# A change to a kernel

A Trainium2 kernel in raw Bass. Each change is traced through the code before it is run; then its result is given, and at the end why.

## The inputs

The reference program's inputs, by name, type and shape:

~~~text
L0_attn_a_x: float32 [2, 1024, 128]
L0_attn_a_time_maa_x: float32 [1, 1, 128]
L0_attn_a_time_maa_w: float32 [1, 1, 128]
L0_attn_a_time_maa_k: float32 [1, 1, 128]
L0_attn_a_time_maa_v: float32 [1, 1, 128]
L0_attn_a_time_maa_r: float32 [1, 1, 128]
L0_attn_a_maa_w1: float32 [128, 128]
L0_attn_a_maa_w2: float32 [4, 32, 128]
L0_attn_a_decay_w1: float32 [128, 64]
L0_attn_a_decay_w2: float32 [64, 128]
L0_attn_a_time_decay: float32 [1, 1, 128]
L0_attn_a_time_faaaa: float32 [1, 16, 1, 1, 8]
L0_attn_a_Wr: float32 [128, 128]
L0_attn_a_Wk: float32 [128, 128]
L0_attn_a_Wv: float32 [128, 128]
L0_attn_a_Wo: float32 [128, 128]
L0_attn_a_ln_g: float32 [128]
L0_attn_a_ln_b: float32 [128]
L0_attn_b_w_qkv: float32 [3072, 128]
L0_attn_b_w_out: float32 [128, 1024]
L0_attn_b_b_out: float32 [128]
L0_ffn_gate_w: float32 [128, 32]
L0_ffn_shared_gate_w: float32 [128, 256]
L0_ffn_shared_up_w: float32 [128, 256]
L0_ffn_shared_down_w: float32 [256, 128]
L0_ffn_routed_gate_w: float32 [32, 128, 256]
L0_ffn_routed_up_w: float32 [32, 128, 256]
L0_ffn_routed_down_w: float32 [32, 256, 128]
~~~

## The kernel

This version passes the check below. Parts that the changes do not touch are left out, as marked.

~~~python
from contextlib import ExitStack
from dataclasses import dataclass
import concourse.bass as bass
from concourse import mybir
F32 = mybir.dt.float32
BF16 = mybir.dt.bfloat16
I32 = mybir.dt.int32
U32 = mybir.dt.uint32
ALU = mybir.AluOpType
ACT = mybir.ActivationFunctionType
AX = mybir.AxisListType.X
P = 128
C = 128
BATCH = 2
SEQ = 1024
TOK = BATCH * SEQ
TILES = TOK // P
CHUNK = 512
CT = CHUNK // P
STEPS = TOK // CHUNK
# ... lines 21 to 24 left out
HEADS_A = 16
N_A = C // HEADS_A
# ... lines 27 to 30 left out
PAIRS = HEADS_B * D_B // P
# ... lines 32 to 34 left out
EXPERTS = 32
INNER = 256
WROW = 2 * INNER + INNER // P * C
SLOT_ROWS = 32
SLOTS = 96
SIDE = P // SLOT_ROWS
# ... lines 41 to 43 left out
HALF_TILES = TILES // 2
TABLE = EXPERTS * HALF_TILES
WARM_FIRST, WARM_BETWEEN = 2, 1
assert SLOTS >= TOK // SLOT_ROWS + EXPERTS - 1 and RUNS % 8 == 0
CONST = {}
# ... lines 49 to 67 left out
def hybrid_block(nc, w, out):
    with ExitStack() as ctx:
        def sb(name, shape, dt=F32):
# ... lines 71 to 73 left out
        psum = ctx.enter_context(nc.psum_tensor("psum", [P, 8 * 512], F32))
        bank = [psum[:, i * 512:i * 512 + 512] for i in range(8)]
# ... lines 76 to 80 left out
        shared_up = sb("shared_up", [P, 2 * INNER])
        shared_down = sb("shared_down", [P, INNER // P * C])
        zeros = sb("zeros", [P, C])
        place_col = sb("place_col", [P, 2])
# ... lines 85 to 90 left out
        stat = sb("stat", [P, 4 * CT])
        arena = sb("arena", [P, ARENA])
        used = [0]
        def carve(n):
            at = used[0]
# ... lines 96 to 98 left out
        def constant(name):
            at, width = CONST[name]
            return const[:, at:at + width]
        ident = constant("ident")
# ... lines 103 to 110 left out
        dve_chain, act_chain, pool_chain = sem("dve_chain"), sem("act_chain"), sem("pool_chain")
# ... lines 112 to 117 left out
        def norm_first(dve, chain, src, centred, square):
# ... lines 119 to 122 left out
            dve.tensor_scalar(var, var, 1.0 / C, EPS, ALU.mult, ALU.add).then_inc(ln_var, 1)
# ... lines 124 to 130 left out
        def norm_power(pool, n, var=var, rstd=rstd):
            pool.wait_ge(ln_var, n + 1)
            pool.tensor_tensor(rstd, var, constant("half")[:, 0:CT], ALU.pow).then_inc(ln_rstd, 1)
# ... lines 134 to 173 left out
        def a_pe(pe):
# ... lines 175 to 208 left out
            def project(c, n):
# ... lines 210 to 216 left out
                if c > 0:
                    pe.wait_ge(s["kv"], N_A * (c - 1) + HALF + n + 1)
                pe.matmul(WIDE[n][:, :], weights, a_x[c % 2][:, 1:CHUNK + 1], start=True, stop=False)
                pe.matmul(WIDE[n][:, :], weights, a_t[(2, 1, 3)[n]], start=False, stop=True).then_inc(s["proj"], 1)
            def spread_rows(c, q):
# ... lines 222 to 227 left out
                else:
                    pe.wait_ge(s["kv"], N_A * c + HALF)
# ... lines 230 to 235 left out
            def pick(c, q):
                pe.wait_ge(s["g"], N_A * c + HALF * q + HALF)
# ... lines 238 to 243 left out
            def add_diagonal(c):
                pe.wait_ge(s["dv"], c + 1)
                pe.matmul(YB[:, :], ident, a_diag, start=False, stop=False).then_inc(s["dvacc"], 1)
# ... lines 247 to 263 left out
            def project_y(c):
                pe.wait_ge(s["yn_copied"], c + 1)
                pe.wait_ge(s["diag"], min(c + 2, STEPS))
                after(pe, s["added"], c)
                if c == 0:
                    pe.wait_ge(loaded_turned, TURNED_LOADS * 16)
                for t in range(CT):
                    i = pe.matmul(OB[:, t * C:t * C + C], a_ynt[:, t * P:t * P + P], wo_turned, start=True, stop=True)
                i.then_inc(s["o"], 1)
            def warm(columns, times=1):
                for _ in range(times):
# ... lines 275 to 278 left out
            pe.matmul(OB[:, 0:1], constant("head_ones"), t_decay, start=True, stop=True).then_inc(s["decay_in"], 1)
# ... lines 280 to 284 left out
            for q in range(2):
                i = pe.transpose(DECAYS[:, q * P:q * P + P], a_spread[:, q * P:q * P + P], ident)
# ... lines 287 to 299 left out
            def keep_busy(c, n):
                after(pe, s["y"], c)
                for _ in range(n):
                    pe.matmul(YB[:, :], ident, wrkvo, start=True, stop=True)
            def keep_busy_last(n):
                pe.wait_ge(s["kv"], N_A * STEPS)
                for _ in range(n):
                    pe.matmul(WIDE[2][:, :], ident, wrkvo, start=True, stop=True)
            for c in range(STEPS + 1):
# ... lines 309 to 319 left out
                if back:
                    pick(c - 1, 1)
                if next_:
                    mix_out(c + 1)
                if back:
# ... lines 325 to 336 stand in the diff
                    decay_hidden(c + 1)
                    decay_out(c + 1)
                    project(c + 1, 0)
                else:
                    if now:
# ... lines 342 to 353 left out
                    project(c + 1, 2)
                if later_:
                    mix_in(c + 2)
                if c == STEPS - 1:
                    pe.wait_ge(s["kv"], N_A * c + HALF + 1)
# ... lines 359 to 364 stand in the diff
                    project_y(c - 1)
        def a_act(act):
            chain = Chain(act, act_chain)
            def norm_x(c):
                act.wait_ge(s["shift"], c + 1)
                after(act, s["xt"], c)
# ... lines 371 to 400 left out
            def decay(c):
                act.wait_ge(s["decay_exp"], c + 1)
                after(act, s["state"], N_A * c)
                act.activation(DECAYS[:, :], a_d, ACT.Exp, scale=-1.0).then_inc(s["d"], 1)
            def projected(c, n):
# ... lines 406 to 410 left out
                elif n == 1:
                    after(act, s["kv"], N_A * (c - 1))
                else:
                    after(act, s["g"], N_A * (c - 1))
# ... lines 415 to 445 left out
            def decay_constant():
                act.wait_ge(s["decay_in"], 1)
                act.activation(a_decay[:, 0:1], OB[:, 0:1], ACT.Copy, scale=1.0 / N_A).then_inc(s["decay_mean"], 1)
# ... lines 449 to 452 left out
            def heads_and_rows():
                act.activation(a_heads.rearrange("p (m h) -> p m h", h=HEADS_A),
                               heads.unsqueeze(1).to_broadcast([P, N_A, HEADS_A]), ACT.Copy, scale=faaaa)
                act.wait_ge(s["rows_in"], 1)
                act.activation(a_rows, DECAYS[:, 0:2 * P], ACT.Copy).then_inc(s["rows"], 1)
            def masks_in():
                act.wait_ge(loaded_later, LATER_LOADS * 16)
                act.wait_ge(masks, 1)
                for n, name in enumerate(("mask_causal", "mask_block")):
                    for j in range(4):
                        rows, at = slice(32 * j, 32 * j + 32), 64 * n + j % 2 * 32
                        act.activation(mask_bf[rows, at:at + 32], constant(name)[rows, :], ACT.Copy)
                for j in range(2):
                    part = slice(64 * j, 64 * j + 64)
                    i = act.activation(pair_bf[part, :].rearrange("p (a b) -> p a b", a=2),
                                       ident[part, part].unsqueeze(1).to_broadcast([64, 2, 64]), ACT.Copy)
                i.then_inc(masks, 1)
            act.wait_ge(zero_row, 1)
            act.activation(stat[:, 0:1], zeros[:, 0:1], ACT.Tanh)
# ... lines 472 to 491 left out
            for c in range(STEPS + 1):
                now, next_, later_, back = c < STEPS, c + 1 < STEPS, c + 2 < STEPS, 1 <= c
                if now:
                    decay(c)
                if later_:
                    copy_x(c + 2)
                if c == STEPS:
                    front_copy(act, 0, 1)
# ... lines 500 to 507 stand in the diff
                    decay_log(c + 1)
                if c == STEPS - 1:
                    copy_diagonal(c)
                if c + 3 < STEPS:
                    norm_x(c + 3)
                if c == STEPS - 1:
                    front_norm(act, 0, 0)
                if next_:
# ... lines 516 to 531 stand in the diff
                if later_:
                    mix(c + 2)
                if c == 1:
# ... lines 535 to 540 stand in the diff
                pool.tensor_tensor(a_rstd[which][c], a_stats[which][c][:, 1:2 * CT:2], constant("half")[:, 0:CT], ALU.pow)\
                    .then_inc(s[("rstd", "rstd_y")[which]], 1)
            def difference(c):
                pool.wait_ge(s["xs"], c + 1)
                after(pool, s["tw"], 2 * c)
                after(pool, s["tv"], 2 * c)
                x = a_x[c % 2]
                pool.tensor_tensor(a_xx, x[:, 0:CHUNK], x[:, 1:CHUNK + 1], ALU.subtract).then_inc(s["xx"], 1)
            def mixed(c, f):
                pool.wait_ge(s["shifted"], 2 * c + f - 1)
                pool.wait_ge(s["xx"], c + 1)
                pool.tensor_tensor(a_t[f], a_t[f], a_xx, ALU.mult).then_inc(s["tv"], 1)
            def products(c):
                pool.wait_ge(s["rkv"], 3 * c + 3)
                after(pool, s["diag_in"], c)
                pool.tensor_tensor(a_ruk, a_r[c % 2], a_k[c % 2], ALU.mult).then_inc(s["ruk"], 1)
            def weigh(c, m):
                pool.wait_ge(s["state"], N_A * c + m + 1)
                after(pool, s["picked"], 2 * c + (m >= HALF))
                pool.tensor_tensor(a_g[m % HALF], a_r[c % 2], a_state[:, m, 0:CHUNK], ALU.mult).then_inc(s["g"], 1)
            def diagonal(c):
                pool.wait_ge(s["diag"], c + 1)
                pool.tensor_tensor(a_diag, a_diag, a_v[c % 2], ALU.mult).then_inc(s["dv"], 1)
# ... lines 564 to 572 left out
            power(0, 2, 3)
            power(0, 3, 4)
            difference(1)
            pool.wait_ge(loaded_later, LATER_LOADS * 16)
            pool.tensor_copy(later_bf, constant("later")).then_inc(zero_row, 1)
            pool.memset(mask_bf, -1e30).then_inc(masks, 1)
# ... lines 579 to 586 stand in the diff
                    weigh(c, 1)
                if c == STEPS - 1:
                    front_power(pool, 0, 0)
                if next_:
                    mixed(c + 1, 2)
                    mixed(c + 1, 3)
# ... lines 593 to 598 left out
                if c == STEPS - 1:
                    front_power(pool, 0, 1)
                if now:
# ... lines 602 to 604 left out
                    for m in range(HALF + 2, N_A):
# ... lines 606 to 608 left out
        def a_dve(dve):
            chain = Chain(dve, dve_chain)
            def statistics(which, c):
                src = x_tok[:, c * CHUNK:c * CHUNK + CHUNK] if which == 0 else XT_BANK
                if which:
                    dve.wait_ge(s["yt"], c + 1)
                for t in range(CT):
                    i = dve.bn_stats(a_bn[:, 6 * t:6 * t + 6], src[:, t * C:t * C + C])
                chain(i)
                for t in range(CT):
                    i = dve.bn_aggr(a_stats[which][c][:, 2 * t:2 * t + 2], a_bn[:, 6 * t:6 * t + 6])
                chain(i)
                var = a_stats[which][c][:, 1:2 * CT:2]
                dve.tensor_scalar(var, var, EPS, None, ALU.add).then_inc(s[("var", "var_y")[which]], 1)
            def shift(which, c, seen):
                dve.wait_ge(s[("rstd", "rstd_y")[which]], seen)
                dve.scalar_tensor_tensor(a_shift[which][c], a_stats[which][c][:, 0:2 * CT:2], -1.0, a_rstd[which][c],
                                         ALU.mult, ALU.mult).then_inc(s[("shift", "shift_y")[which]], 1)
            def mixed(c, f):
# ... lines 628 to 630 left out
                dve.scalar_tensor_tensor(a_t[f], WIDE[f][:, :], (maa_w, maa_k)[f], a_xx, ALU.add, ALU.mult)\
                   .then_inc(s["tw"], 1)
            def first_states(c, q):
                part = a_state[:, HALF * q:HALF * q + HALF]
                after(dve, s["g"], N_A * (c - 1) + HALF * q + HALF)
                if c % HALVES == 0:
                    chain(dve.memset(part[:, :, 0], 0.0))
                else:
                    dve.wait_ge(s["state"], N_A * (c - 1) + HALF * q + HALF)
                    chain(dve.tensor_copy(part[:, :, 0], part[:, :, CHUNK]))
            def key_value(c, m):
# ... lines 642 to 645 left out
                dve.tensor_tensor(a_kv[m % HALF], a_k[c % 2], WIDE[m % HALF][:, :], ALU.mult).then_inc(s["kv"], 1)
            def scan(c, m):
                if m == 0:
                    dve.wait_ge(s["d"], c + 1)
                dve.wait_ge(s["kv"], N_A * c + m + 1)
                dve.tensor_tensor_scan(a_state[:, m, 1:CHUNK + 1], DECAYS[:, :], a_kv[m % HALF], a_state[:, m, 0:1],
                                       ALU.mult, ALU.add).then_inc(s["state"], 1)
            def add_output(c):
                dve.wait_ge(s["o"], c + 1)
                chunk = x_tok[:, c * CHUNK:c * CHUNK + CHUNK]
                dve.tensor_tensor(chunk, chunk, OB[:, :], ALU.add).then_inc(s["added"], 1)
# ... lines 657 to 664 left out
            def own_rows():
                dve.wait_ge(loaded_later, LATER_LOADS * 16)
                dve.reduce_sum(place_col[:, 0:1], constant("later"), AX).then_inc(ids, 1)
# ... lines 668 to 671 left out
                dve.tensor_scalar(spare[:, :], spare[:, :], place_col[:, 0:1], None, ALU.add).then_inc(ids, 1)
            dve.wait_ge(loaded_x[0], 16)
            statistics(0, 0)
            chain(dve.memset(a_x[0][:, 0:1], 0.0))
            shift(0, 0, 1)
            dve.wait_ge(loaded_x[1], 16)
            statistics(0, 1)
            mean_weights()
            shift(0, 1, 2)
# ... lines 681 to 683 left out
            for c in (2, 3):
                dve.wait_ge(loaded_x[c], 16)
                statistics(0, c)
                shift(0, c, c + 1)
            for c in range(STEPS):
# ... lines 689 to 709 left out
                if back:
                    statistics(1, c - 1)
                scan(c, 3)
                if c == STEPS - 1:
                    front_shift(dve, 0, 0)
                first_states(c, 1)
                for m in range(HALF, N_A):
                    key_value(c, m)
                if back:
                    shift(1, c - 1, c)
                if c == STEPS - 1:
                    front_shift(dve, 0, 1)
                for m in range(HALF, N_A):
# ... lines 723 to 738 stand in the diff
        used[0] = 0
        f_gated = [carve(CHUNK) for _ in range(2)]
        f_h = [carve(CHUNK) for _ in range(2)]
        f_slot_col, f_slot_row = carve(1), carve(SLOTS)
        assert used[0] <= F_ROWS_AT, used[0]
        @dataclass
        class Half:
# ... lines 746 to 749 left out
            taken: object
            over: object = None
            cmp: object = None
            jump: object = None
            counts: object = None
            rank: object = None
        def first_half():
            return dict(upto=carve(TABLE), slots=carve(EXPERTS), first=carve(EXPERTS), taken=carve(EXPERTS),
                        over=carve(EXPERTS), cmp=carve(EXPERTS + 1))
        used[0] = TABLES_AT
        f_half0 = Half(place=carve(TABLE), counts=bank[6][:, 0:TABLE], rank=bank[6][:, TABLE:2 * TABLE], **first_half())
        f_half1 = Half(upto=carve(TABLE), place=carve(TABLE), slots=carve(EXPERTS), first=carve(EXPERTS),
                       taken=carve(EXPERTS), jump=carve(EXPERTS), counts=bank[7][:, 0:TABLE], rank=bank[7][:, TABLE:2 * TABLE])
        f_picks = [carve(TABLE) for _ in range(2)] + [carve(HALF_TILES)]
# ... lines 764 to 768 left out
        f_one_hot = sb("one_hot", [P, EXPERTS * TILES], BF16)
        f_slot_at, f_row = sb("slot_at", [P, SLOTS], I32), sb("row", [P, TILES], U32)
        f_to = sb("to", [P, RUNS], U32)
        f_gx = [carve(ROW) for _ in range(8)]
        f_gxt = [carve(P) for _ in range(2)]
        f_sg, f_sh = ([a[:, i * INNER:i * INNER + INNER] for i in range(2)] for a in f_gated)
        f_sht = [f_h[0][:, i * INNER:i * INNER + INNER] for i in range(2)]
        f_gy = [carve(C) for _ in range(4)]
        f_w = [carve(WROW) for _ in range(6)]
        f_w_act, f_w_dve = ([carve(WROW) for _ in range(5)] for _ in range(2))
        assert used[0] <= F_SMALL_AT, used[0]
        EARLY, EARLY_TILES, EARLY_AT = 2, 2 * CT, used[0] - WROW
# ... lines 781 to 791 left out
        f_bn, f_stats = carve(CT * 6), [carve(2 * CT) for _ in range(STEPS)]
        f_rstd, f_shift = ([carve(CT) for _ in range(STEPS)] for _ in range(2))
# ... lines 794 to 796 left out
        signals = ("ids shift xn xn_last xt xt_copied logits best scored scaled counts placed slot_col slot_row rows shared gated h y_shared down "
# ... lines 798 to 800 left out
        PER.update({n: STEPS for n in "shift xn xt xt_copied logits best scaled y_shared down".split()})
        PER.update(shift=STEPS - 1, xn=STEPS - 1)
        PER.update({n: 2 for n in "ids counts placed".split()})
        PER.update(scored=3)
        PER.update({n: 1 for n in "xn_last slot_col slot_row rows".split()})
        PER.update(shared=4 * STEPS, gated=2 * STEPS, h=2 * STEPS)
        gathered = [sem(f"f_gathered{c}") for c in range(STEPS)]
        scattered, returned = sem("f_scattered"), [sem(f"f_returned{j}") for j in range(4)]
        slot_in, w_slot = [sem(f"f_slot_in{j}") for j in range(8)], [sem(f"f_w_slot{j}") for j in range(6)]
        def front_done(eng, k, name, count):
            if count > 0:
                eng.wait_ge(t[name], PER[name] * k + count)
        def rows_bank(k, c):
            if k == 0:
                return bank[(2, 3, 1, 0)[c]]
            return ring("rows", c, 0) if c < EARLY else bank[c % 2]
# ... lines 817 to 824 stand in the diff
            return col[:, c * width:c * width + width]
        def front_statistics(dve, chain, c, between=lambda: None):
            for i in range(CT):
                ins = dve.bn_stats(f_bn[:, 6 * i:6 * i + 6], x_tok[:, c * CHUNK + i * C:c * CHUNK + i * C + C])
            chain(ins)
            between()
# ... lines 831 to 834 left out
            dve.tensor_scalar(var, var, EPS, None, ALU.add).then_inc(ln_var, 1)
        def front_power(pool, k, c):
            norm_power(pool, c + LN_F[k], f_stats[c][:, 1:2 * CT:2], f_rstd[c])
        def front_shift(dve, k, c):
            dve.wait_ge(ln_rstd, LN_F[k] + c + 1)
            dve.scalar_tensor_tensor(f_shift[c], f_stats[c][:, 0:2 * CT:2], -1.0, f_rstd[c], ALU.mult, ALU.mult)\
               .then_inc(t["shift"], 1)
        def front_norm(act, k, c):
            front_done(act, k, "shift", c + 1)
            for i in range(CT):
                ins = act.activation(rows_of(k, c)[:, i], x_tok[:, c * CHUNK + i * C:c * CHUNK + i * C + C],
                                     ACT.Identity, scale=f_rstd[c][:, i:i + 1], bias=f_shift[c][:, i:i + 1])
            ins.then_inc(t["xn"], 1)
        def front_turn(pe, k, c):
            if c == STEPS - 1:
                front_done(pe, k, "xn_last", 1)
            else:
                front_done(pe, k, "xn", c + 1)
            for i in range(CT):
                mm = pe.transpose(rows_bank(k, c)[:, i * P:i * P + P], rows_of(k, c)[:, i], ident)
            mm.then_inc(t["xt"], 1)
        def front_copy(act, k, c):
            front_done(act, k, "xt", c + 1)
            act.activation(turned_rows(k, c), rows_bank(k, c)[:, :], ACT.Copy).then_inc(t["xt_copied"], 1)
        def front_logits(pe, k, c):
            front_done(pe, k, "xt_copied", c + 1)
            for i in range(CT):
# ... lines 862 to 886 stand in the diff
        def front_score(act, k, part):
            front_done(act, k, "best", 2 * part + 2)
            cols = slice(part * HALF_TILES, part * HALF_TILES + HALF_TILES)
            if part == 0:
                act.activation(f_score[:, cols], f_best[:, cols], ACT.Exp, scale=-1.0).then_inc(t["scored"], 1)
            else:
                act.activation(f_score[:, cols], f_best[:, cols], ACT.Sigmoid).then_inc(t["scored"], 1)
        def front_inverse(dve, chain, k):
            front_done(dve, k, "scored", 1)
            score = f_score[:, 0:HALF_TILES]
            chain(dve.tensor_scalar(score, score, 1.0, None, ALU.add))
            dve.reciprocal(score, score).then_inc(t["scored"], 1)
        def front_scale(pool, k, c):
            front_done(pool, k, "xt", c + 1)
            front_done(pool, k, "scored", 2 if c < EARLY else 3)
            rows = rows_of(k, c)
            pool.tensor_tensor(rows, rows, part_of(f_score, c).unsqueeze(2).to_broadcast([P, CT, C]), ALU.mult)\
                .then_inc(t["scaled"], 1)
        def row_ids(dve, k):
            starts, own = constant("tile_start"), place_col[:, 0:1]
            if k == 1:
                dve.tensor_scalar(f_xs[:, EARLY_TILES:, C], starts[:, EARLY_TILES:], own, None, ALU.add).then_inc(t["ids"], 1)
            else:
                dve.tensor_scalar(f_xs[:, :, C], starts, own, None, ALU.add).then_inc(t["ids"], 2)
        def early_row_ids(dve):
            dve.tensor_scalar(f_early_xs[:, :, C], constant("tile_start")[:, 0:EARLY_TILES], place_col[:, 0:1], None, ALU.add)\
               .then_inc(t["ids"], 1)
        by = lambda a: a.rearrange("p (e i) -> p e i", e=EXPERTS)
        spread = lambda a: a.unsqueeze(2).to_broadcast([P, EXPERTS, HALF_TILES])
        tile_reset = constant("tile_reset")[:, 0:2 * TABLE:2]
        def count_tokens(pe, k, part):
            front_done(pe, k, "best", 2 * part + 2)
            pe.wait_ge(zero_row, 2)
            out = ring("place", 0, 0) if k == 1 and part == 0 else bank[6 + part]
            pe.matmul(out[:, 0:TABLE], ones_bf, one_hot_of(part), start=True, stop=True)
            pe.matmul(out[:, TABLE:2 * TABLE], later_bf, one_hot_of(part), start=True, stop=True).then_inc(t["counts"], 1)
        def whole_slots(dve, chain, a):
            chain(dve.tensor_scalar(a.slots, by(a.upto)[:, :, HALF_TILES - 1], SLOT_ROWS / 2 - 0.5, ROUNDER, ALU.add, ALU.add))
            chain(dve.tensor_scalar(a.slots, a.slots, ROUNDER, None, ALU.subtract))
        def row_numbers(dve, chain, a, part):
            cols = slice(part * HALF_TILES, part * HALF_TILES + HALF_TILES)
            chain(dve.tensor_tensor(a.place, a.place, one_hot_of(part), ALU.mult))
            chain(dve.reduce_sum(f_place_row[:, cols], a.place.rearrange("p (e i) -> p i e", e=EXPERTS), AX))
            dve.tensor_copy(f_row[:, cols], f_place_row[:, cols]).then_inc(t["placed"], 1)
        def first_slots(dve, chain, k):
            a = half_of(k, 0)
            if k == 0:
                front_done(dve, k, "counts", 1)
            else:
                dve.wait_ge(h["logits_in"], EARLY + 1)
            chain(dve.tensor_tensor_scan(a.upto, tile_reset, a.counts, 0.0, ALU.mult, ALU.add))
            whole_slots(dve, chain, a)
            chain(dve.tensor_tensor_scan(a.taken, a.slots, zeros[:, 0:EXPERTS], 0.0, ALU.add, ALU.add))
            chain(dve.tensor_tensor(a.over, by(a.upto)[:, :, HALF_TILES - 1], a.slots, ALU.subtract))
            chain(dve.tensor_tensor(a.first, a.taken, a.slots, ALU.subtract))
        def first_rows(dve, chain, k):
            a = half_of(k, 0)
# ... lines 944 to 953 stand in the diff
            start = by(a.counts)[:, :, 0]
            chain(dve.tensor_tensor(start, start, before.over, ALU.add))
            chain(dve.tensor_tensor_scan(a.upto, tile_reset, a.counts, 0.0, ALU.mult, ALU.add))
            whole_slots(dve, chain, a)
            chain(dve.tensor_tensor_scan(a.taken, a.slots, zeros[:, 0:EXPERTS], before.taken[:, EXPERTS - 1:EXPERTS],
                                         ALU.add, ALU.add))
            chain(dve.tensor_tensor(a.first, a.taken, a.slots, ALU.subtract))
            chain(dve.tensor_tensor(a.jump, a.first, before.taken, ALU.subtract))
            chain(dve.tensor_tensor(a.place, a.upto, a.rank, ALU.add))
            chain(dve.scalar_tensor_tensor(by(a.upto), by(a.place), 0.0, spread(a.jump), ALU.is_ge, ALU.mult))
# ... lines 964 to 969 stand in the diff
        LATE = (1, 2)
        def shared_in(pe, k, c):
            front_done(pe, k, "h", 2 * c)
            for n in (0, 2, 1, 3):
                pe.matmul(bank[2 + n][:, :], shared_up[:, n * P:n * P + P], turned_rows(k, c),
                          start=True, stop=True).then_inc(t["shared"], 1)
        def shared_out(pe, k, c):
            front_done(pe, k, "h", 2 * c + 2)
            front_done(pe, k, "down", c)
            front_done(pe, k, "placed", 1)
            for i in range(CT):
                for half in range(2):
                    mm = pe.matmul(bank[6][:, i * C:i * C + C], f_h[half][:, i * P:i * P + P],
                                   shared_down[:, half * C:half * C + C], start=(half == 0), stop=(half == 1))
            mm.then_inc(t["y_shared"], 1)
        def gate_shared(act, k, c, n):
            front_done(act, k, "shared", 4 * c + 2 * n + 1)
            front_done(act, k, "h", 2 * (c - 1) + n + 1)
            act.activation(f_gated[n], bank[2 + n][:, :], ACT.Silu).then_inc(t["gated"], 1)
        def product_shared(dve, k, c):
            front_done(dve, k, "y_shared", c)
            for n in range(2):
                front_done(dve, k, "shared", 4 * c + 2 * n + 2)
                front_done(dve, k, "gated", 2 * c + n + 1)
                dve.tensor_tensor(f_h[n], f_gated[n], bank[4 + n][:, :], ALU.mult).then_inc(t["h"], 1)
        def add_shared(dve, k, c):
            chunk = x_tok[:, c * CHUNK:c * CHUNK + CHUNK]
            front_done(dve, k, "y_shared", c + 1)
            dve.tensor_tensor(chunk, chunk, bank[6][:, :], ALU.add).then_inc(t["down"], 1)
        def f_pe(pe, k):
            def done(eng, name, count):
                if count > 0:
# ... lines 1002 to 1009 stand in the diff
            else:
                shared_out(pe, k, 0)
                shared_in(pe, k, 1)
                front_turn(pe, k, 2)
                front_turn(pe, k, 3)
# ... lines 1015 to 1018 left out
            shared_in(pe, k, late)
            done(pe, "slot_col", 1)
            pe.matmul(bank[7][0:1, 0:P], f_slot_col, ident, start=True, stop=True).then_inc(t["slot_row"], 1)
            shared_out(pe, k, late)
            for c in range(late + 1, STEPS):
                shared_in(pe, k, c)
# ... lines 1025 to 1030 left out
            def find(s):
                expert_at[s] = pe.value_load(f_slot_at[0:1, SIDE * s:SIDE * s + 1], min_val=0, max_val=(EXPERTS - 1) * WROW)
            def side_weights(s, at, n):
                return (experts[:, bass.ds(expert_at[s] + at, n)], f_w_act[s % 5][:, at:at + n],
                        f_w_dve[s % 5][:, at:at + n], f_w[s % 6][:, at:at + n])
            def turn_in(s):
                pe.wait_ge(slot_in[s % 8], 16 * (RUNS // 8 * k + s // 8 + 1))
                pe.transpose(bank[s % 2][:, 0:P], f_gx[s % 8][:, 0:C], ident).then_inc(t["gx_t"], 1)
            def gate_up(s):
# ... lines 1040 to 1043 left out
                for j, weights in enumerate(side_weights(s, 0, 2 * INNER)):
                    rows = slice(SLOT_ROWS * j, SLOT_ROWS * j + SLOT_ROWS)
                    mm = pe.matmul(bank[2 + s % 2][rows, :], f_gxt[s % 2][:, rows], weights, start=True, stop=True)
                mm.then_inc(t["gu"], 1)
            def turn_h(s):
                done(pe, "sh", s + 1)
                for half in range(2):
                    part = slice(half * P, half * P + P)
                    mm = pe.transpose(bank[4 + s % 2][:, part], f_sh[s % 2][:, part], ident)
                mm.then_inc(t["sh_t"], 1)
            def down(s):
                done(pe, "sht", s + 1)
                done(pe, "y_copied", s - 1)
                for half in range(2):
                    for j, weights in enumerate(side_weights(s, 2 * INNER + half * C, C)):
                        rows = slice(half * P + SLOT_ROWS * j, half * P + SLOT_ROWS * j + SLOT_ROWS)
                        mm = pe.matmul(bank[6 + s % 2][SLOT_ROWS * j:SLOT_ROWS * j + SLOT_ROWS, 0:C], f_sht[s % 2][:, rows],
# ... lines 1061 to 1069 left out
                if 0 <= s - 2:
                    down(s - 2)
                if 0 <= s - 1 < RUNS:
                    turn_h(s - 1)
        def f_act(act, k):
            def done(eng, name, count):
# ... lines 1076 to 1083 stand in the diff
                gate_shared(act, k, 0, 1)
                front_norm(act, k, 2)
                gate_shared(act, k, 1, 0)
                front_copy(act, k, 2)
                gate_shared(act, k, 1, 1)
                front_copy(act, k, 3)
            front_score(act, k, 1)
            for c in range(LATE[k], STEPS):
                for n in range(2):
                    gate_shared(act, k, c, n)
            def copy_in(s):
                done(act, "gx_t", s + 1)
                done(act, "gu", s - 1)
                act.activation(f_gxt[s % 2], bank[s % 2][:, 0:P], ACT.Copy).then_inc(t["gxt"], 1)
            def gate(s):
                done(act, "gu", s + 1)
                done(act, "sh", s - 1)
                act.activation(f_sg[s % 2], bank[2 + s % 2][:, 0:INNER], ACT.Silu).then_inc(t["sg"], 1)
            def copy_y(s):
                done(act, "y", s + 1)
                after(act, returned[s % 4], 16 * (RUNS // 4 * k + s // 4))
                act.activation(f_gy[s % 4], bank[6 + s % 2][:, 0:C], ACT.Copy).then_inc(t["y_copied"], 1)
            def copy_weights(s):
                done(act, "y", s - 4)
                at = act.value_load(f_slot_at[0:1, SIDE * s + 1:SIDE * s + 2], min_val=0, max_val=(EXPERTS - 1) * WROW)
                act.activation(f_w_act[s % 5], experts[:, bass.ds(at, WROW)], ACT.Copy).then_inc(t["w_act"], 1)
# ... lines 1110 to 1119 left out
                    gate(s)
                if 0 <= s - 2:
                    copy_y(s - 2)
        def f_dve(dve, chain, k):
            def done(eng, name, count):
                if count > 0:
# ... lines 1126 to 1132 stand in the diff
            dve.wait_ge(ln_rstd, LN_F[k] + STEPS)
            for i in range(CT):
                ins = dve.tensor_scalar(rows_of(k, c)[:, i], x_tok[:, c * CHUNK + i * C:c * CHUNK + i * C + C],
                                        f_stats[c][:, 2 * i:2 * i + 1], f_rstd[c][:, i:i + 1], ALU.subtract, ALU.mult)
            ins.then_inc(t["xn_last"], 1)
# ... lines 1138 to 1144 stand in the diff
            product_shared(dve, k, late)
            done(dve, "slot_row", 1)
            chain(dve.tensor_scalar(f_slot_row[0:1, :], bank[7][0:1, 0:SLOTS], float(WROW), None, ALU.mult))
            dve.tensor_copy(f_slot_at[0:1, :], f_slot_row[0:1, :]).then_inc(t["rows"], 1)
            for c in range(late, STEPS):
                add_shared(dve, k, c)
                if c + 1 < STEPS:
                    product_shared(dve, k, c + 1)
            def product(s):
                done(dve, "sg", s + 1)
                done(dve, "sh_t", s - 1)
                dve.tensor_tensor(f_sh[s % 2], f_sg[s % 2], bank[2 + s % 2][:, INNER:2 * INNER], ALU.mult)\
                   .then_inc(t["sh"], 1)
            def copy_h(s):
                done(dve, "sh_t", s + 1)
                done(dve, "y", s - 1)
                dve.tensor_copy(f_sht[s % 2], bank[4 + s % 2][:, 0:INNER]).then_inc(t["sht"], 1)
            def copy_weights(s):
                done(dve, "y", s - 4)
                at = dve.value_load(f_slot_at[0:1, SIDE * s + 2:SIDE * s + 3], min_val=0, max_val=(EXPERTS - 1) * WROW)
                dve.tensor_copy(f_w_dve[s % 5], experts[:, bass.ds(at, WROW)]).then_inc(t["w_dve"], 1)
# ... lines 1166 to 1177 left out
        def add_experts(dve, k, c):
            dve.wait_ge(gathered[c], 16 * (k + 1))
            part = slice(c * CHUNK, c * CHUNK + CHUNK)
            return dve.tensor_tensor(x_tok[:, part], x_tok[:, part], f_back[:, part], ALU.add)
        def scatter(pool, k, tiles):
            last = tiles[-1] // HALF_TILES
            front_done(pool, k, "scaled", 2 * last + 2)
            front_done(pool, k, "ids", last + 1)
            front_done(pool, k, "placed", last + 1)
            pool.wait_ge(zeroed, 64)
            for i in tiles:
                pool.indirect_dma_start(out=sorted_x[k], out_offset=bass.IndirectOffsetOnAxis(ap=f_row[:, i:i + 1], axis=0),
                                        in_=row_of(k, i), in_offset=None).then_inc(scattered, 16)
        def f_pool(pool, k):
            def done(eng, name, count):
                if count > 0:
                    eng.wait_ge(t[name], PER[name] * k + count)
# ... lines 1195 to 1203 stand in the diff
            front_scale(pool, k, 2)
            front_scale(pool, k, 3)
            scatter(pool, k, range(HALF_TILES, TILES))
            def address(s):
                pool.wait_ge(slot_in[s % 8], 16 * (RUNS // 8 * k + s // 8 + 1))
# ... lines 1209 to 1218 left out
        def f_sp(sp, k):
# ... lines 1220 to 1222 left out
            def weights(s):
                done(sp, "y", s - 5)
                at = sp.value_load(f_slot_at[0:1, SIDE * s + 3:SIDE * s + 4], min_val=0, max_val=(EXPERTS - 1) * WROW)
                sp.dma_start(f_w[s % 6], w["experts"][:, bass.ds(at, WROW)]).then_inc(w_slot[s % 6], 16)
# ... lines 1227 to 1251 left out
        b_v = [carve(TILES_B * P).rearrange("p (i d) -> p i d", d=P) for _ in range(2)]
# ... lines 1253 to 1263 left out
        b_low = arena[:, used[0]:EARLY_AT]
        b_picks = [b_low[:, TABLE:2 * TABLE], f_early_half["upto"], b_low[:, 2 * TABLE:2 * TABLE + HALF_TILES]]
# ... lines 1266 to 1273 left out
        for b in range(BATCH):
            at = 0
            for level in range(1, LEVELS + 1):
                width = SEQ // 2 ** level
                b_pool[b].append(coarse_of[b][0] if level == 1 else coarse_of[b][1][:, at:at + width])
                at += 0 if level == 1 else width
        h = {n: sem("b_" + n) for n in (
            "shift xn xt x pooled packed packed_odd ready coarse proj drained scored subbed turned expd weighed merged summed y_out z_out divided normed o biased "
# ... lines 1282 to 1303 left out
        S, Y, Z = bank[2:4], bank[4:6], bank[6:8]
# ... lines 1305 to 1359 left out
        def b_pe(pe):
# ... lines 1361 to 1370 left out
            def bank_free(kind, n, j):
# ... lines 1372 to 1375 left out
                before = turn_of[kind, n, j] - 2
# ... lines 1377 to 1398 left out
            def project_last(n):
                at = n // PAIRS * CHUNK + 3 * P
# ... lines 1401 to 1416 left out
            def scores(n, part):
# ... lines 1418 to 1427 left out
                for i in range(part.start, part.stop):
                    for r in range(2):
                        for head in range(2):
                            rows = slice(head * D_B, head * D_B + D_B)
                            at = (i - part.start) * 64
# ... lines 1433 to 1527 left out
        def b_act(act):
            def norm_x(c):
                act.wait_ge(h["shift"], c - 1)
# ... lines 1531 to 1575 left out
            def copy_places():
                front_done(act, 1, "counts", 1)
                act.activation(b_low[:, 0:2 * TABLE], ring("place", 0, 0)[:, 0:2 * TABLE], ACT.Copy).then_inc(h["logits_in"], 1)
# ... lines 1579 to 1622 left out
        def b_dve(dve, chain):
            def statistics(c):
                chain(add_experts(dve, 0, c))
                for t in range(CT):
                    i = dve.bn_stats(b_bn[:, 6 * t:6 * t + 6], x_tok[:, c * CHUNK + t * C:c * CHUNK + t * C + C])
                chain(i)
                for t in range(CT):
                    i = dve.bn_aggr(b_stats[c][:, 2 * t:2 * t + 2], b_bn[:, 6 * t:6 * t + 6])
                chain(i)
                var = b_stats[c][:, 1:2 * CT:2]
                dve.tensor_scalar(var, var, EPS, None, ALU.add).then_inc(ln_var, 1)
# ... lines 1634 to 1639 left out
            def shift(c):
                dve.wait_ge(ln_rstd, LN_B + c + 1)
                dve.scalar_tensor_tensor(b_shift[c], b_stats[c][:, 0:2 * CT:2], -1.0, b_rstd[c], ALU.mult, ALU.mult)\
                   .then_inc(h["shift"], 1)
            def pool_first(c):
# ... lines 1645 to 1647 left out
                dve.tensor_tensor(to, two[:, :, :, 0], two[:, :, :, 1], ALU.add).then_inc(h["pooled"], 1)
            def pool_rest(b):
                for level in range(2, LEVELS + 1):
                    dve.wait_ge(h["pooled"], pooled_up_to(level - 1, b))
                    two = b_pool[b][level - 2].rearrange("p (n two) -> p n two", two=2)
                    dve.tensor_tensor(b_pool[b][level - 1], two[:, :, 0], two[:, :, 1], ALU.add).then_inc(h["pooled"], 1)
# ... lines 1654 to 1679 left out
            def gather_out(n, j):
                dve.wait_ge(h["biased"], n // PAIRS + 1)
                dve.wait_ge(h["o"], 2 * n + j + 1)
                at = n // PAIRS * SEQ + j * CHUNK
# ... lines 1684 to 1760 left out
        def b_pool_engine(pool):
            def merge(n):
# ... lines 1763 to 1766 left out
                for j, (whole, some) in enumerate(merged_columns(b_e[n % 2])):
                    if j:
                        pool.wait_ge(h["merged"], MERGES * n + j)
                    pool.tensor_tensor(whole, whole, some, ALU.add).then_inc(h["merged"], 1)
# ... lines 1771 to 1778 left out
            def pool_first(c):
# ... lines 1780 to 1782 left out
                pool.tensor_tensor(to, two[:, :, :, 0], two[:, :, :, 1], ALU.add).then_inc(h["pooled"], 1)
            def pool_rest(b):
                for level in range(2, LEVELS + 1):
                    pool.wait_ge(h["pooled"], pooled_up_to(level - 1, b))
                    two = b_pool[b][level - 2].rearrange("p (n two) -> p n two", two=2)
                    pool.tensor_tensor(b_pool[b][level - 1], two[:, :, 0], two[:, :, 1], ALU.add).then_inc(h["pooled"], 1)
# ... lines 1789 to 1802 left out
            for n in range(UNITS):
# ... lines 1804 to 1822 left out
                for j in range(2):
# ... lines 1824 to 1826 left out
                    pool.tensor_tensor(b_yn[:, part], b_y[:, part], b_rec[:, part], ALU.mult).then_inc(h["normed"], 1)
# ... lines 1828 to 1838 left out
        def b_sp(sp):
# ... lines 1840 to 1844 left out
            sp.dma_start(b_bias, w["b_out"].to_broadcast([P, C])).then_inc(bias_in, 16)
# ... lines 1846 to 1873 left out
        def _(sp):
# ... lines 1875 to 1893 left out
            for k in range(2):
                empty = sorted_x[k].rearrange("(s p) c -> p s c", p=P)
                sp.dma_start(empty[:, :, 0:C], zeros[:, :].unsqueeze(1).to_broadcast([P, RUNS, C])).then_inc(zeroed, 16)
# ... lines 1897 to 1907 left out
        def _(pe):
# ... lines 1909 to 1913 left out
        def _(act):
# ... lines 1915 to 1919 left out
        def _(pool):
            pool.memset(zeros[:, :], 0.0).then_inc(zero_row, 1)
# ... lines 1922 to 1927 left out
        def _(dve):
# ... lines 1929 to 1934 left out
def _constants():
    import numpy as np
    c = np.zeros((P, CONST_COLS), np.float32)
    def put(name, value):
        at, width = CONST[name]
# ... lines 1940 to 1996 left out
~~~

## The check

Each version is built for the chip and then run in the instruction-level simulator with its race detector on. The run must end, and the outputs must be finite and agree with the reference within bounds. A version can fail by a data race, a semaphore race, a deadlock, NaN or inf, wrong values, a read of memory that it has not written, or a refusal by the build. The simulator fills memory that was never written with NaN and refuses most reads of bytes that still belong to an earlier tile. The race detector takes semaphore waits and drains, with what follows from them, as order. Queue order serves between TensorE's matmuls and transposes, except in the row-tile case below; on another engine it does not order a compute instruction's write after an earlier compute instruction's read, whatever the distance. It also counts as data races, when nothing orders them, two engines on one PSUM bank and 32-partition quadrant, reads included; two matmuls from different row tiles of one tiling mode into one bank and quadrant; and two Pool instructions in which different Q7 cores both read or both write the same 16 partitions, the cores being counted from each operand's start partition. A wait on an engine's compute instruction covers its earlier compute instructions. Most reads of SBUF or PSUM bytes last written under another tensor's name are refused, padding included.

## Change 1, to the kernel above

~~~diff
--- before.py
+++ after.py
@@ -325,12 +325,13 @@
                     turn_y(c - 1)
                 if next_ and c < 2:
                     keep_busy(c, 2 - c)
-                if c >= 2:
+                if 2 <= c < STEPS:
                     project_y(c - 2)
                 if c == STEPS:
+                    shared_in(pe, 0, 0)
+                    front_turn(pe, 0, 2)
                     pe.wait_ge(s["y"], STEPS)
                     count_tokens(pe, 0, 0)
-                    shared_in(pe, 0, 0)
                 if now:
                     spread_rows(c, 1)
                 if next_:
@@ -359,6 +360,7 @@
                     front_turn(pe, 0, 0)
                     keep_busy_last(1)
                     pe.wait_ge(loaded_later, LATER_LOADS * 16)
+                    project_y(c - 1)
                     front_logits(pe, 0, 0)
                     front_turn(pe, 0, 1)
                 if c == STEPS:
@@ -500,8 +502,7 @@
                 if back:
                     copy_y(c - 1)
                 if c == STEPS:
-                    front_score(act, 0, 0)
-                    act.activation(stat[:, 0:1], zeros[:, 0:1], ACT.Silu)
+                    front_norm(act, 0, 2)
                 if next_:
                     shift_mixed(c + 1)
                     hidden(c + 1)
@@ -516,16 +517,16 @@
                     projected(c + 1, 0)
                 if back:
                     norm_y(c - 1)
-                if c == STEPS - 1:
-                    front_norm(act, 0, 1)
                 if c == STEPS:
-                    gate_shared(act, 0, 0, 0)
+                    front_score(act, 0, 0)
+                    front_copy(act, 0, 2)
                 if next_:
                     projected(c + 1, 1)
                     copy_diagonal(c)
                 if back:
                     copy_back(c - 1)
                 if c == STEPS:
+                    gate_shared(act, 0, 0, 0)
                     gate_shared(act, 0, 0, 1)
                 if next_:
                     projected(c + 1, 2)
@@ -535,6 +536,7 @@
                     masks_in()
                 if c == STEPS - 1:
                     front_copy(act, 0, 0)
+                    front_norm(act, 0, 1)
         def a_pool(pool):
             def power(which, c, seen):
                 pool.wait_ge(s[("var", "var_y")[which]], seen)
@@ -579,8 +581,8 @@
             for c in range(STEPS + 1):
                 now, next_, later_, back = c < STEPS, c + 1 < STEPS, c + 2 < STEPS, 1 <= c
                 if c == STEPS:
+                    front_power(pool, 0, 2)
                     power(1, c - 1, c)
-                    front_power(pool, 0, 2)
                 if now:
                     products(c)
                     weigh(c, 0)
@@ -723,16 +725,15 @@
                     scan(c, m)
                 if c == 0:
                     own_rows()
-            route(dve, chain, 0, 0, 2)
-            statistics(1, STEPS - 1)
             add_output(STEPS - 2)
-            front_inverse(dve, chain, 0)
-            shift(1, STEPS - 1, STEPS)
             dve.wait_ge(s["added"], STEPS - 1)
             front_statistics(dve, chain, STEPS - 2)
+            route(dve, chain, 0, 0, 1)
+            front_shift(dve, 0, 2)
+            statistics(1, STEPS - 1)
+            route(dve, chain, 0, 1, 1, lambda: shift(1, STEPS - 1, STEPS))
             first_slots(dve, chain, 0)
-            front_shift(dve, 0, 2)
-            first_rows(dve, chain, 0)
+            front_inverse(dve, chain, 0)
             add_output(STEPS - 1)
             dve.wait_ge(s["added"], STEPS)
             return chain
@@ -817,8 +818,8 @@
         def logits_bank(k, c, chunks=1):
             if k == 1 and c < EARLY:
                 return ring("logits", c, 0)[:, 0:CT * EXPERTS]
-            at = c % 2 * CT * EXPERTS
-            return (bank[0] if k == 1 else bank[(2, 1)[c // 2]])[:, at:at + chunks * CT * EXPERTS]
+            at = c % 2 * CT * EXPERTS if k == 1 else 0
+            return (bank[0] if k == 1 else rows_bank(k, c))[:, at:at + chunks * CT * EXPERTS]
         def half_of(k, part):
             return f_half1 if part else f_half0 if k == 0 else f_half_early
         def part_of(col, c, width=CT):
@@ -862,25 +863,29 @@
                 mm = pe.matmul(logits_bank(k, c)[:, i * EXPERTS:i * EXPERTS + EXPERTS],
                                turned_rows(k, c)[:, i * P:i * P + P], gate_w[:, :], start=True, stop=True)
             mm.then_inc(t["logits"], 1)
-        def route(dve, chain, k, c, chunks):
+        def route(dve, chain, k, c, chunks, between=lambda: None):
+            width = chunks * CT * EXPERTS
             if k == 1 and c < EARLY:
                 dve.wait_ge(h["logits_in"], c + chunks)
-                logit, picks = b_low[:, 0:TABLE], b_picks
+                logit, picks = b_low[:, c * CT * EXPERTS:c * CT * EXPERTS + width], b_picks
             else:
                 front_done(dve, k, "logits", c + chunks)
-                logit, picks = logits_bank(k, c, 2), f_picks
-            wide_shape = [P, chunks * CT, EXPERTS]
+                logit, picks = logits_bank(k, c, chunks), f_picks
+            shape = [P, chunks * CT, EXPERTS]
             logit = logit.rearrange("p (i e) -> p i e", e=EXPERTS)
             best = f_best[:, c * CT:c * CT + chunks * CT]
-            wide = lambda a: a.unsqueeze(2).to_broadcast(wide_shape)
-            is_best, key = (a.rearrange("p (i e) -> p i e", e=EXPERTS) for a in picks[0:2])
-            falling = constant("expert_rank").unsqueeze(1).to_broadcast(wide_shape)
+            wide = lambda a: a.unsqueeze(2).to_broadcast(shape)
+            is_best, key = (a[:, 0:width].rearrange("p (i e) -> p i e", e=EXPERTS) for a in picks[0:2])
+            rank = picks[2][:, 0:chunks * CT]
+            falling = constant("expert_rank").unsqueeze(1).to_broadcast(shape)
             chain(dve.reduce_max(best, logit, AX))
             chain(dve.tensor_tensor(is_best, logit, wide(best), ALU.is_ge))
             chain(dve.tensor_tensor(key, is_best, falling, ALU.mult))
-            chain(dve.reduce_max(picks[2], key, AX))
-            dve.tensor_tensor(one_hot_of(c // 2).rearrange("p (e i) -> p i e", e=EXPERTS), falling, wide(picks[2]),
-                              ALU.is_equal).then_inc(t["best"], chunks)
+            chain(dve.reduce_max(rank, key, AX))
+            between()
+            at = c % 2 * CT
+            dve.tensor_tensor(one_hot_of(c // 2).rearrange("p (e i) -> p i e", e=EXPERTS)[:, at:at + chunks * CT, :],
+                              falling, wide(rank), ALU.is_equal).then_inc(t["best"], chunks)
             front_done(dve, k, "best", c + chunks)
         def one_hot_of(part):
             return f_one_hot[:, part * TABLE:part * TABLE + TABLE]
@@ -944,10 +949,6 @@
             chain(dve.tensor_tensor(a.place, a.upto, a.rank, ALU.add))
             chain(dve.tensor_tensor(by(a.place), by(a.place), spread(a.first), ALU.add))
             row_numbers(dve, chain, a, 0)
-            chain(dve.tensor_scalar(a.cmp[:, 0:EXPERTS], a.taken, place_col[:, 1:2], None, ALU.is_le))
-            chain(dve.reduce_sum(a.cmp[:, EXPERTS:], a.cmp[:, 0:EXPERTS], AX))
-            chain(dve.scalar_tensor_tensor(a.cmp[:, EXPERTS:], a.cmp[:, EXPERTS - 1:EXPERTS], -float(EXPERTS), a.cmp[:, EXPERTS:],
-                                           ALU.mult, ALU.add))
         def second_places(dve, chain, k):
             before, a = half_of(k, 0), half_of(k, 1)
             front_done(dve, k, "counts", 2)
@@ -964,6 +965,10 @@
             chain(dve.tensor_tensor(a.place, a.place, a.upto, ALU.add))
             chain(dve.tensor_tensor(by(a.place), by(a.place), spread(before.taken), ALU.add))
             row_numbers(dve, chain, a, 1)
+            chain(dve.tensor_scalar(before.cmp[:, 0:EXPERTS], before.taken, place_col[:, 1:2], None, ALU.is_le))
+            chain(dve.reduce_sum(before.cmp[:, EXPERTS:], before.cmp[:, 0:EXPERTS], AX))
+            chain(dve.scalar_tensor_tensor(before.cmp[:, EXPERTS:], before.cmp[:, EXPERTS - 1:EXPERTS], -float(EXPERTS), before.cmp[:, EXPERTS:],
+                                           ALU.mult, ALU.add))
             chain(dve.tensor_scalar(before.cmp[:, 0:EXPERTS], a.taken, place_col[:, 1:2], None, ALU.is_le))
             chain(dve.reduce_sum(f_slot_col, before.cmp, AX))
             dve.tensor_scalar(f_slot_col, f_slot_col, EXPERTS - 1.0, None, ALU.min).then_inc(t["slot_col"], 1)
@@ -1002,8 +1007,9 @@
                     eng.wait_ge(t[name], PER[name] * k + count)
             late = LATE[k]
             if k == 0:
-                front_turn(pe, k, 2)
                 front_logits(pe, k, 2)
+                for _ in range(4):
+                    pe.matmul(rows_bank(k, 3)[:, :], ident, shared_up[:, :], start=True, stop=True)
                 front_turn(pe, k, 3)
                 front_logits(pe, k, 3)
                 shared_out(pe, k, 0)
@@ -1076,8 +1082,6 @@
                 if count > 0:
                     eng.wait_ge(t[name], PER[name] * k + count)
             if k == 0:
-                front_norm(act, k, 2)
-                front_copy(act, k, 2)
                 front_copy(act, k, 3)
             else:
                 gate_shared(act, k, 0, 0)
@@ -1126,7 +1130,7 @@
                     eng.wait_ge(t[name], PER[name] * k + count)
             if k == 0:
                 front_statistics(dve, chain, 3)
-                product_shared(dve, k, 0)
+                first_rows(dve, chain, k)
             else:
                 row_ids(dve, k)
             c = STEPS - 1
@@ -1138,7 +1142,11 @@
             if k == 1:
                 add_shared(dve, k, 0)
                 product_shared(dve, k, 1)
-            route(dve, chain, k, 2, 2)
+                route(dve, chain, k, 2, 2)
+            else:
+                route(dve, chain, k, 2, 1)
+                product_shared(dve, k, 0)
+                route(dve, chain, k, 3, 1)
             late = LATE[k]
             add_shared(dve, k, late - 1)
             second_places(dve, chain, k)
@@ -1195,9 +1203,8 @@
             if k == 0:
                 front_scale(pool, k, 0)
                 front_scale(pool, k, 1)
-                scatter(pool, k, range(0, 2))
                 front_power(pool, k, 3)
-                scatter(pool, k, range(2, HALF_TILES))
+                scatter(pool, k, range(0, HALF_TILES))
             else:
                 front_power(pool, k, 2)
                 front_power(pool, k, 3)
~~~

### Trace

1. Inventory, in the diff's order.
- PE loop: `project_y(c - 2)` no longer runs at c=4. `shared_in(pe, 0, 0)` moves ahead of `count_tokens(pe, 0, 0)`, and `front_turn(pe, 0, 2)` joins it. Banks 2 to 5 and bank 1; semaphores shared, xt.
- PE, c=3: `project_y(2)` is added before `front_logits(pe, 0, 0)`. OB; semaphore o.
- Act: norm 2, score 0, copy 2 and the first shared gate change places; `front_norm(act, 0, 1)` moves to the end of c=3. The Silu warm-up into `stat` goes.
- Pool: `front_power(pool, 0, 2)` goes before `power(1, 3, 4)`.
- DVE tail: route is split in two one-chunk calls, around `statistics(1, 3)`.
- `logits_bank`: for k=0 the logits go to columns 0:128 of `rows_bank(0, c)`, banks 2, 3, 1, 0.
- `route`: widths follow `chunks`; a `between` hook is added.
- `first_rows` loses the `cmp` block; `second_places` gains it.
- `f_pe`: four filler matmuls into bank 0. `f_act`: two calls removed. `f_dve`: `first_rows` added, route split. `f_pool`: one scatter of all tiles 0 to 7.

2. `project_y(2)` at c=3. It waits for `yn_copied` 3, `diag` min(4, 4)=4 and `after(pe, s["added"], 2)`. Act issues `copy_back(2)` in its c=3 trip before `front_copy(act, 0, 0)`, and `copy_diagonal(3)` earlier still. DVE's `add_output(2)` comes after the loop and waits for o=3, which this call gives. The last `project_y(3)` waits for added 3, given by that add. No cycle shows in the printed lines.

3. Does `front_norm(act, 0, 2)` close a cycle? It waits for shift 3, from `front_shift(dve, 0, 2)`, after `route(dve, chain, 0, 0, 1)`. Route needs logits 1, issued by PE in its c=3 trip after xt_copied 1, which Act gives at the end of c=3. The shift needs `ln_rstd` from `front_power(pool, 0, 2)`, now Pool's first call at c=4, whose variance comes from `front_statistics(dve, chain, 2)`, issued before route. The chain ends. PE's `front_turn(pe, 0, 2)` waits for xn 3, which follows from it.

4. `route` widths. With chunks=1, width = 4*32 = 128; `is_best` and `key` are [P, 4, 32]; `rank` is [P, 4]. The one-hot write uses `at = c % 2 * CT`, so chunk 0 fills tiles 0:4 and chunk 1 tiles 4:8. With chunks=2 and even c, at=0 and width is 256, as `TABLE` demands. `best` rises by `chunks` per call. For k=1, c=0, chunks=2 the slice of `b_low` is 0:256, the old one. Shapes agree.

5. `between=lambda: shift(1, STEPS - 1, STEPS)` runs after `chain(... reduce_max(rank ...))`. The shift waits for rstd_y 4, which Pool computes after var_y 4 from `statistics(1, 3)`, already issued. It touches only `a_shift` and statistics. Closed by the order of the DVE calls.

6. Logits banks. `front_logits` c=1 now writes bank 3, columns 0:128, after `front_done(pe, k, "xt_copied", c + 1)`, so the turned rows there have been evacuated. Chunk 0 does the same in bank 2. The question is who writes banks 2 and 3 next.

7. `shared_in(pe, 0, 0)`: its only wait is `front_done(pe, k, "h", 2 * c)`, with count 0, and `if count > 0` skips it. It then runs `for n in (0, 2, 1, 3)` on `bank[2 + n][:, :]`: banks 2, 4, 3, 5, full 512 columns with `start=True`. Banks 2 and 3 hold logits 0 and logits 1. Before the change `count_tokens(pe, 0, 0)` stood in front; its `front_done(pe, k, "best", 2)` held PE until both chunks had been routed. Now it stands behind.

8. Could another wait serve? PE's c=4 trip issues `turn_y(3)`; then `keep_busy` is skipped (`next_` false), `project_y` is skipped (`2 <= c < STEPS` false), and `shared_in(pe, 0, 0)` comes next. Nothing stands between the turn and it. On DVE, `statistics(1, 3)` waits with `dve.wait_ge(s["yt"], c + 1)`, that is 4, for that very turn, and `route(dve, chain, 0, 1, 1, ...)` is issued after it. So any wait ahead of `turn_y(3)` in the PE queue, in lines left out too, cannot stand for the completion of route 1: that would be a cycle. The route's `reduce_max(best, logit, AX)` and `is_ge` read bank 3, while PE may already be writing bank 3 with n=1. The read is not ordered before the write.

9. Where is `front_logits(pe, 0, 1)`? Its call is in a left-out part. It must precede `count_tokens` on PE, since that waits for best 2. The printed stretch from `turn_y(3)` to `count_tokens` does not contain it, so it precedes the turn and therefore `shared_in`. The overwrite follows the logits. Its values would be wrong too: columns 0:128 of the shared product would stand where the logits stood. The PSUM page also makes a PE write beside a VectorE read in one bank and quadrant a collision.

10. Bank 2: route 0 reads it once logits 1 has arrived. `shared_in` follows `turn_y(3)`, whose input comes from Act's `copy_y(3)`, issued before `front_norm(act, 0, 2)`. So shift 3 is not on that path, and no printed wait orders route 0 before the write either. This one rests partly on left-out lines.

11. Remaining places. The `cmp` block in `second_places` reads `before.taken` before overwriting `before.cmp[:, 0:EXPERTS]`, with `chain` around each step. The single scatter waits for scaled 2, ids 1, placed 1; `placed` now comes from `first_rows` in `f_dve`, which waits on nothing from Pool's scatter. `front_logits(pe, 0, 2)` uses bank 1 after xt_copied 3, which Act's `front_copy(act, 0, 2)` gives. `product_shared(dve, 0, 0)` reads banks 4 and 5, no logits bank. The four fillers write bank 0 ahead of turn 3; whether bank 0 is idle rests on left-out aliases.

12. Weighing. The deadlock questions close on the printed order. The unordered pair in bank 3, PE `shared_in` n=1 against DVE `route(0, 1)`, exists on every schedule because yt 4 releases both sides and best 2 is awaited only later. The race detector should meet it, or the bank 2 pair, before any output is compared. Wrong routing values rank second. The forecast is a data race on PSUM.

Verdict before the run: it fails with a data race (chance of passing: 4 in 100).

### Result

The version failed with a data race.

~~~text
PsumBankConflict: PSUM bank conflict (core 0): PE WRITE(psum) and the earlier DVE READ(psum) both use PSUM bank 2, partitions 0-31, and nothing orders them: the earlier instruction is DVE instruction #194 and engine PE is only synchronized with DVE instructions through #182.
Prior Instruction I-9985 : DVE TensorTensor wait:S[dve_chain]>=35 out=[dt.float32@arena_set+12926:[[23808, 128], [1, 128]]] in=[dt.float32@psum_set+1024:[[4096, 128], [1, 128]], dt.float32@arena_set+23496:[[23808, 128], [1, 4], [0, 32]]] op=AluOpType.is_ge  update:S[dve_chain]++1
Current Instruction I-1297 :  PE Matmult out=[dt.float32@psum_set+1024:[[4096, 128], [1, 512]]] in=[dt.float32@arena_set+5483:[[23808, 128], [1, 512]], dt.float32@shared_up_set:[[512, 128], [1, 128]]] start_tensor_calc=True stop_tensor_calc=True tile_size=(128, 128) tile_position=(0, 0)  update:S[f_shared]++1
~~~

## Trying a fix

Steps 7 and 10 found this fault. PE I-1297, `shared_in` with n=0, writes bank 2 (offset 1024). DVE I-9985, #194, is route 0's `is_ge` reading it, while PE is synchronized only through #182. `count_tokens` supplies the missing `best` 2 wait, also covering bank 3.

~~~diff
--- before.py
+++ after.py
@@ -329,8 +329,8 @@
                     project_y(c - 2)
                 if c == STEPS:
-                    shared_in(pe, 0, 0)
                     front_turn(pe, 0, 2)
                     pe.wait_ge(s["y"], STEPS)
                     count_tokens(pe, 0, 0)
+                    shared_in(pe, 0, 0)
                 if now:
                     spread_rows(c, 1)
~~~

`count_tokens` waits for `best` 2, whose second increment follows both routes' reads of banks 2 and 3, so `shared_in` then overwrites spent logits. Both routes need only work already issued before that wait, so no cycle appears in printed lines. The remaining risk is a hidden second fault: the early turn in bank 1, or the four fillers in bank 0, whose other uses rest on left-out aliases. Chance of passing: 77 in 100.

The patched version passed the check.

The run confirms that `shared_in` behind `count_tokens` orders the bank 2 reads before the write and that no second fault shows in the check; the patched version was not run on a chip. The patch cures the fault and restores the old order of these two calls. It gives up shared matmuls ahead of the routing wait and keeps the early turn and fillers. Neither was tested alone.

## Why change 1 failed

The deciding rule is in the message and on the PSUM page of the Trainium skill: two engines on one bank and quadrant need an order. By that page a chip raises `PSUM_COLLISION` when the two accesses meet in time; the matmul also overwrites the logits. The passing kernel kept logits in bank 2 too, but `count_tokens` stood first and its wait for `best` 2 covered the routing.

The trace in hindsight. Steps 7 and 8 decided it, and they hold. The message names bank 2, which step 10 ranked second because it rested partly on left-out lines; the result settles that doubt. No run names the bank 3 pair, though the same missing wait left it open by the printed lines; the patched version orders both. Step 9's place for `front_logits(pe, 0, 1)` was inferred from the printed waits; the call itself is in left-out lines.

False: step 12, "yt 4 releases both sides": on the two sides of the pair, DVE waits for it, in `statistics(1, 3)`, while PE's `turn_y(3)` gives it. False: step 5, "touches only `a_shift` and statistics": it also reads `a_rstd[which][c]`. Step 11 left bank 0 open; the patched version keeps the fillers there and passed.

To carry over. When matmuls that write PSUM move ahead of a call that waits, list the waits that call supplied, and check each bank and quadrant written against another engine's reads and writes still pending there.
